# Conditional-weight residual kernel: masked weights split into three bf16 parts through DRAM scratch in half-piece steps, with hand-placed semaphores on all five engines

A Trainium2 kernel in raw Bass, reviewed for correctness before it was run.

## The reference

~~~python
import numpy as np
import jax
import jax.numpy as jnp
def _softmax(x, axis=-1):
    return jax.nn.softmax(x, axis=axis)
def _gelu(x):
    return jax.nn.gelu(x, approximate=True)
def _silu(x):
    return jax.nn.silu(x)
def _sigmoid(x):
    return jax.nn.sigmoid(x)
def _layernorm(x, axis=-1, eps=1e-05):
    m = jnp.mean(x, axis=axis, keepdims=True)
    v = jnp.var(x, axis=axis, keepdims=True)
    return (x - m) / jnp.sqrt(v + eps)
def _scatter_add(tgt, idx, src, axis=0):
    return tgt.at[idx].add(src)
def _segment_sum(src, seg, n):
    return jax.ops.segment_sum(src, seg, n)
kernel_name = 'mk_cond_resid_d1_seqx_r2_b8e4bc'
def setup_inputs(seed: int=0):
    np.random.seed(seed)
    _w = jnp.asarray
    def _rec_inputs():
        import jax
        import jax.numpy as jnp
        _rk = jax.random.key(seed)
        x = 7.22e-05 + 1 * jax.random.normal(jax.random.fold_in(_rk, 1), (128, 128, 512), jnp.float32)
        _lenS = 128 - jax.random.randint(jax.random.fold_in(_rk, 7), (128,), 0, max(1, 128 // 4) + 1, jnp.int32)
        _lenS2 = 128 - jax.random.randint(jax.random.fold_in(_rk, 8), (128,), 0, max(1, 128 // 4) + 1, jnp.int32)
        cond_8 = jax.random.uniform(jax.random.fold_in(_rk, 11), (128, 8), jnp.float32, 0.0, 0.999837)
        return (x, cond_8)
    x, cond_8 = _rec_inputs()
    def _L0_cond_setup():
        import jax, jax.numpy as jnp
        import numpy as np
        key = jax.random.key(seed)
        k1, k2, k3, k4, k5 = jax.random.split(key, 5)
        B, N, T, O, G = (32, 128, 512, 512, 8)
        x = jax.random.normal(k1, (B, N, T), dtype=jnp.float32)
        y = jax.random.uniform(k2, (B, G), dtype=jnp.float32)
        weight = jax.random.normal(k3, (G, O, T), dtype=jnp.float32) * (1.0 / np.sqrt(T))
        mask = jax.random.uniform(k4, (O, T), dtype=jnp.float32)
        bias = jax.random.normal(k5, (O,), dtype=jnp.float32)
        return {'x': x, 'y': y, 'weight': weight, 'mask': mask, 'bias': bias}
    _L0_cond_all = _L0_cond_setup()
    _L0_cond_in = {k: v for k, v in _L0_cond_all.items() if k in ('weight', 'mask', 'bias')}
    del _L0_cond_all
    return {'x': x, 'cond_8': cond_8, 'L0_cond_weight': _L0_cond_in['weight'], 'L0_cond_mask': _L0_cond_in['mask'], 'L0_cond_bias': _L0_cond_in['bias']}
def reference(x, cond_8, L0_cond_weight, L0_cond_mask, L0_cond_bias):
    import jax
    import jax.numpy as jnp
    def _L0_cond_ref(x, y, weight, mask, bias):
        import jax, jax.numpy as jnp
        import numpy as np
        masked_w = weight * mask[None, :, :]
        w_bot = jnp.einsum('bg,got->bot', y, masked_w)
        return jnp.einsum('bnt,bot->bno', x, w_bot) + bias
    x = x + _L0_cond_ref(x, cond_8, L0_cond_weight, L0_cond_mask, L0_cond_bias)
    return x
_drawn_inputs = setup_inputs
def setup_inputs(seed=0):
    import zlib
    import numpy as np
    out = dict(_drawn_inputs(seed))
    spreads = {}
    factors = {}
    for name, (base, spread) in spreads.items():
        noise = np.random.default_rng([zlib.crc32(name.encode()), seed]).standard_normal(out[name].shape)
        drawn = base * np.exp(spread * noise) if base else spread * noise
        out[name] = jnp.asarray(drawn.astype(out[name].dtype))
    for name, factor in factors.items():
        out[name] = (out[name] * factor).astype(out[name].dtype)
    return out
~~~

## The kernel

A first version; none has passed the check yet.

The kernel computes `x + einsum(x, y·(weight*mask)) + bias` on one core. Weights are masked and split into three bf16 parts in half pieces, written to a DRAM scratch, and read back with row duplication. One 96-row bf16 matmul then gives the per-batch weights at near fp32 accuracy. A second fp32 matmul applies them to x, and VectorE adds bias and residual in place over the consumed weights. The early preparation buffers live inside the not yet used half of `wbot[1]`, and preparation, stage 1 and stage 2 are interleaved by one shared task list.

~~~python
import concourse.bass as bass
from concourse import mybir
from contextlib import ExitStack
NB, NN, NT, NO, NG = 128, 128, 512, 512, 8
P = 128
BB = 32
BATCHES = NB // BB
SLICE = 128
SLICES = NO // SLICE
KT = NT // P
OJ = 2
OG = 8
CO = OG * OJ
CS = SLICE // CO
ROWS = NG * OJ
DUPS = (3, 2, 1)
PROD = sum(DUPS)
KROWS = PROD * ROWS
BANK = 512
CW = OG * P
LC = 2
RING = 4
GB = BANK // NN
GROUPS = BB // GB
UNITS = BATCHES * SLICES
CHUNKS = KT * CS
BURST = CHUNKS // GROUPS
PIECES = SLICES * KT
HW = CW // 2
HALVES = 2 * PIECES
EARLY = 16
RAW = (5, 3)
PARTS = (6, 3)
MASKS = RING
MROW = 96
START = 8
EACH = 2
S1B = 4
S2B = 2
MB = 2
Y_STEPS = 5 + 3 * OJ
X_AT = [2 + 17 * g // 10 for g in range(GROUPS)]
def cond_resid_kernel(nc: bass.Bass, x, w, mask, y, bias, spread, pick, out, scratch):
    fp32 = mybir.dt.float32
    bf16 = mybir.dt.bfloat16
    ALU = mybir.AluOpType
    ACT = mybir.ActivationFunctionType
    assert HW == BANK and BB * OJ * OG == BANK and BURST == S1B and KROWS <= MROW and MROW + CS * OJ <= P
    tasks = []
    halves = iter(range(HALVES + 2))
    def prepare(n):
        for _ in range(n):
            h = next(halves, None)
            if h is not None:
                tasks.extend((kind, j) for kind, j in (("store", h - 2), ("mask", h), ("split", h - 1))
                             if 0 <= j < HALVES)
    prepare(START)
    for k in range(KT):
        tasks += [("s1", c) for c in range(k * CS, (k + 1) * CS)]
        prepare(EACH)
    for g in range(UNITS * GROUPS):
        if g + GROUPS < UNITS * GROUPS:
            tasks += [("s1", (g + GROUPS) * BURST + c) for c in range(BURST)]
        prepare(1)
        tasks.append(("s2", g))
    ctx = ExitStack()
    with ctx:
        def sb(name, shape, dt):
            return ctx.enter_context(nc.sbuf_tensor(name, shape, dt))
        def sem(name):
            return ctx.enter_context(nc.semaphore(name))
        WB = KT * BB * SLICE
        wbot = [sb(f"wbot{i}", [P, WB], fp32) for i in range(2)]
        xs = sb("xs", [P, BB, KT, NN], fp32)
        wring = sb("wring", [P, RING, LC * CW], bf16)
        mask_sb = [wring[MROW:MROW + CS * OJ, i, :].bitcast(fp32) for i in range(MASKS)]
        small = sb("small", [P, NB * OJ], bf16)
        ydiag = small[0:KROWS, :].rearrange("p (b o) -> p b o", o=OJ)
        spread_sb = small[MROW:MROW + CS * OJ, :].bitcast(fp32)
        bias_sb = sb("bias_sb", [P, SLICES], fp32)
        def wtile(u):
            return wbot[u % 2][:, :].rearrange("p (k b o) -> p k b o", k=KT, b=BB)
        def staged(g):
            u, gg = divmod(g, GROUPS)
            return wtile(u)[:, KT - 1, gg * GB:(gg + 1) * GB, :]
        room = [WB // 2]
        def early(words):
            room[0] += words
            assert room[0] <= WB
            return wbot[1][:, room[0] - words:room[0]]
        raw = ([early(HW) for _ in range(RAW[0])],
               [sb(f"raw{i}", [P, HW], fp32)[:, :] for i in range(RAW[1])])
        parts = ([early(3 * HW // 2).bitcast(bf16).rearrange("p (j c) -> p j c", j=3) for _ in range(PARTS[0])],
                 [sb(f"parts{i}", [P, 3, HW], bf16)[:, :, :] for i in range(PARTS[1])])
        def slot(ring, h):
            late = h >= EARLY
            h0 = EARLY if late else 0
            n = len(ring[late])
            return ring[late][(h - h0) % n], h - n if h - n >= h0 else None
        y_rep = wbot[0][0:KROWS, 0:NB]
        y_rest = wbot[0][0:KROWS, NB:2 * NB]
        y_sum = wbot[0][0:KROWS, 2 * NB:4 * NB].rearrange("p (o b) -> p o b", o=OJ)
        pick_sb = wbot[0][0:KROWS, 7 * NB:7 * NB + 3 * OJ]
        y_bf = [wbot[0][0:KROWS, (4 + i) * NB:(4 + i) * NB + NB // 2].bitcast(bf16) for i in range(3)]
        ps1 = [ctx.enter_context(nc.psum_tensor(f"ps1_{i}", [P, BANK], fp32)) for i in range(S1B)]
        ps2 = [ctx.enter_context(nc.psum_tensor(f"ps2_{i}", [P, BANK], fp32)) for i in range(S2B)]
        psm = [ctx.enter_context(nc.psum_tensor(f"psm_{i}", [P, BANK], fp32)) for i in range(MB)]
        s_const = sem("s_const")
        s_raw = [sem(f"s_raw{i}") for i in range(RAW[0] + RAW[1])]
        s_mask = [sem(f"s_mask{i}") for i in range(MASKS)]
        s_mrep = sem("s_mrep")
        s_masked = sem("s_masked")
        s_w1 = sem("s_w1")
        s_rest = sem("s_rest")
        s_w2 = sem("s_w2")
        s_w3 = sem("s_w3")
        s_scr = [sem(f"s_scr{i}") for i in range(PIECES)]
        s_y = sem("s_y")
        s_wring = [sem(f"s_wring{i}") for i in range(RING)]
        s_s1 = sem("s_s1")
        s_eva = sem("s_eva")
        s_evd = sem("s_evd")
        s_x = [sem(f"s_x{i}") for i in range(GROUPS)]
        s_s2 = sem("s_s2")
        s_o = sem("s_o")
        s_out = [sem(f"s_out{i}") for i in range(2)]
        block = ctx.enter_context(nc.Block())
        def scratch_written(eng, h):
            eng.wait_ge(s_scr[h // 2], 16 * (h % 2 + 1))
        def raw_loaded(eng, h):
            late = h >= EARLY
            h0 = EARLY if late else 0
            i, turn = (h - h0) % RAW[late], (h - h0) // RAW[late]
            eng.wait_ge(s_raw[i + (RAW[0] if late else 0)], 16 * (turn + 1))
        def load_raw(eng, h):
            dst, before = slot(raw, h)
            if before is not None:
                eng.wait_ge(s_w3, before + 1)
            late = h >= EARLY
            i = (h - (EARLY if late else 0)) % RAW[late] + (RAW[0] if late else 0)
            eng.dma_start(dst, w[h // 2, :, h % 2 * HW:(h % 2 + 1) * HW]).then_inc(s_raw[i], 16)
            piece = h // 2
            if h % 2 == 0:
                if piece >= MASKS:
                    eng.wait_ge(s_mrep, 2 * (piece - MASKS + 1))
                eng.dma_start(mask_sb[piece % MASKS], mask[piece]).then_inc(s_mask[piece % MASKS], 16)
        def evacuated(eng, chunks):
            if chunks > 0:
                eng.wait_ge(s_eva, (chunks + 1) // 2)
            if chunks > 1:
                eng.wait_ge(s_evd, chunks // 2)
        def evacuate(eng, n):
            u, c = divmod(n, CHUNKS)
            k, c = divmod(c, CS)
            eng.wait_ge(s_s1, n + 1)
            if u >= 2:
                eng.wait_ge(s_s2, GROUPS * (u - 1))
                if k == KT - 1:
                    eng.wait_ge(s_out[u % 2], 16 * GROUPS * (u // 2))
            if u == 1 and k == KT // 2 and c < 2:
                for piece in range(EARLY // 2):
                    eng.wait_ge(s_scr[piece], 32)
            dst = wtile(u)[:, k, :, c * CO:(c + 1) * CO].rearrange("p b (g o) -> p g b o", o=OJ)
            src = ps1[n % S1B][:, :].rearrange("p (g b o) -> p g b o", g=OG, o=OJ)
            if n % 2 == 0:
                eng.activation(dst, src, ACT.Copy).then_inc(s_eva, 1)
            else:
                eng.tensor_copy(dst, src).then_inc(s_evd, 1)
        @block.sync
        def _(eng):
            at = 0
            for d in DUPS:
                eng.dma_start(y_rep[at:at + ROWS * d, :],
                              bass.AP(tensor=y.tensor, offset=y.offset,
                                      ap=[[NB, NG], [0, OJ * d], [1, NB]])).then_inc(s_const, 16)
                at += ROWS * d
            eng.dma_start(pick_sb, pick).then_inc(s_const, 16)
            eng.dma_start(spread_sb, spread).then_inc(s_const, 16)
            eng.dma_start(bias_sb[:, :], bias).then_inc(s_const, 16)
            def load_chunks(m):
                if m * LC >= UNITS * CHUNKS:
                    return
                u, c = divmod(m * LC, CHUNKS)
                k, c = divmod(c, CS)
                piece = (u % SLICES) * KT + k
                if u < SLICES:
                    scratch_written(eng, 2 * piece + 1)
                if m >= RING:
                    eng.wait_ge(s_s1, (m - RING + 1) * LC)
                at = 0
                for part, d in enumerate(DUPS):
                    rows = scratch[piece, part, c * ROWS:(c + LC) * ROWS, :]
                    src = bass.AP(tensor=rows.tensor, offset=rows.offset,
                                  ap=[[LC * CW, ROWS], [0, d], [1, LC * CW]])
                    eng.dma_start(wring[at:at + ROWS * d, m % RING, :], src)\
                       .then_inc(s_wring[m % RING], 16)
                    at += ROWS * d
            def load_x(batch, g):
                if batch:
                    eng.wait_ge(s_o, (SLICES * batch - 1) * GROUPS + g + 1)
                eng.dma_start(xs[:, g * GB:(g + 1) * GB, :, :], x[batch, :, g * GB:(g + 1) * GB, :, :])\
                   .then_inc(s_x[g], 16)
            for m in range(RING - 1):
                load_chunks(m)
            for kind, i in tasks:
                if kind == "s1":
                    if i % LC == 0:
                        load_chunks(i // LC + RING - 1)
                    if i < CHUNKS and i % (CHUNKS // 2) == CHUNKS // 2 - 1:
                        load_x(0, i // (CHUNKS // 2))
                if kind == "s2":
                    if i < GROUPS - 2:
                        load_x(0, i + 2)
                    for batch in range(1, BATCHES):
                        at = i - (batch * SLICES - 1) * GROUPS
                        if at in X_AT:
                            load_x(batch, X_AT.index(at))
        @block.gpsimd
        def _(eng):
            for kind, h in tasks:
                if kind == "split":
                    src, to = slot(raw, h)[0], slot(parts, h)[0]
                    eng.wait_ge(s_rest, h + 1)
                    eng.wait_ge(s_w2, h + 1)
                    eng.tensor_tensor(to[:, 2, :], src, to[:, 1, :], ALU.subtract).then_inc(s_w3, 1)
        @block.scalar
        def _(eng):
            def store_out(g):
                u, gg = divmod(g, GROUPS)
                eng.wait_ge(s_o, g + 1)
                eng.dma_start(out[u, :, gg * GB:(gg + 1) * GB, :], staged(g)).then_inc(s_out[u % 2], 16)
            for h in range(RAW[0]):
                load_raw(eng, h)
            loaded = RAW[0]
            for kind, i in tasks:
                if kind == "mask":
                    to, before = slot(parts, i)
                    if before is not None:
                        scratch_written(eng, before)
                    eng.wait_ge(s_masked, i + 1)
                    eng.activation(to[:, 0, :], slot(raw, i)[0], ACT.Copy).then_inc(s_w1, 1)
                if kind == "split":
                    eng.wait_ge(s_rest, i + 1)
                    eng.activation(slot(parts, i)[0][:, 1, :], slot(raw, i)[0], ACT.Copy).then_inc(s_w2, 1)
                if kind == "store":
                    eng.wait_ge(s_w3, i + 1)
                    eng.dma_start(scratch[i // 2].rearrange("j p c -> p j c")[:, :, i % 2 * HW:(i % 2 + 1) * HW],
                                  slot(parts, i)[0]).then_inc(s_scr[i // 2], 16)
                    while loaded < HALVES and (slot(raw, loaded)[1] is None or slot(raw, loaded)[1] <= i):
                        load_raw(eng, loaded)
                        loaded += 1
                if kind == "s1" and i % 2 == 0:
                    if i == 0:
                        eng.wait_ge(s_y, Y_STEPS)
                    evacuate(eng, i)
                if kind == "s2" and i:
                    store_out(i - 1)
            store_out(UNITS * GROUPS - 1)
            for i in range(2):
                eng.wait_ge(s_out[i], 16 * GROUPS * (UNITS // 2))
            for i in range(PIECES):
                eng.wait_ge(s_scr[i], 32)
        @block.vector
        def _(eng):
            steps = [0]
            def step(ins):
                steps[0] += 1
                ins.then_inc(s_y, 1)
                eng.wait_ge(s_y, steps[0])
            eng.wait_ge(s_const, 16 * 6)
            step(eng.tensor_copy(y_bf[0], y_rep))
            step(eng.tensor_tensor(y_rest, y_rep, y_bf[0], ALU.subtract))
            step(eng.tensor_copy(y_bf[1], y_rest))
            step(eng.tensor_tensor(y_rest, y_rest, y_bf[1], ALU.subtract))
            step(eng.tensor_copy(y_bf[2], y_rest))
            for o in range(OJ):
                step(eng.tensor_scalar(y_sum[:, o, :], y_bf[0], pick_sb[:, o:o + 1], None, ALU.mult))
                step(eng.scalar_tensor_tensor(out=y_sum[:, o, :], in0=y_bf[1],
                                              scalar=pick_sb[:, OJ + o:OJ + o + 1],
                                              in1=y_sum[:, o, :], op0=ALU.mult, op1=ALU.add))
                step(eng.scalar_tensor_tensor(out=ydiag[:, :, o], in0=y_bf[2],
                                              scalar=pick_sb[:, 2 * OJ + o:2 * OJ + o + 1],
                                              in1=y_sum[:, o, :], op0=ALU.mult, op1=ALU.add))
            assert steps[0] == Y_STEPS
            for kind, i in tasks:
                if kind == "mask":
                    src = slot(raw, i)[0]
                    raw_loaded(eng, i)
                    eng.wait_ge(s_mrep, i + 1)
                    eng.tensor_tensor(src, psm[i % MB][:, :], src, ALU.mult).then_inc(s_masked, 1)
                if kind == "split":
                    src = slot(raw, i)[0]
                    eng.wait_ge(s_masked, i + 1)
                    eng.wait_ge(s_w1, i + 1)
                    eng.tensor_tensor(src, src, slot(parts, i)[0][:, 0, :], ALU.subtract).then_inc(s_rest, 1)
                if kind == "s1" and i % 2 == 1:
                    evacuate(eng, i)
                if kind == "s2":
                    u, gg = divmod(i, GROUPS)
                    sl = u % SLICES
                    eng.wait_ge(s_s2, i + 1)
                    eng.scalar_tensor_tensor(
                        out=staged(i), in0=ps2[i % S2B][:, :].rearrange("p (b n) -> p b n", b=GB),
                        scalar=bias_sb[:, sl:sl + 1], in1=xs[:, gg * GB:(gg + 1) * GB, sl, :],
                        op0=ALU.add, op1=ALU.add).then_inc(s_o, 1)
        @block.tensor
        def _(eng):
            eng.wait_ge(s_const, 16 * 6)
            for kind, i in tasks:
                if kind == "mask":
                    piece = i // 2
                    eng.wait_ge(s_mask[piece % MASKS], 16 * (piece // MASKS + 1))
                    if i >= MB:
                        eng.wait_ge(s_masked, i - MB + 1)
                    eng.matmul(psm[i % MB][:, :], spread_sb,
                               mask_sb[piece % MASKS][:, i % 2 * HW:(i % 2 + 1) * HW],
                               start=True, stop=True).then_inc(s_mrep, 1)
                if kind == "s1":
                    m, batch = i // LC, i // CHUNKS // SLICES
                    if i == 0:
                        eng.wait_ge(s_y, Y_STEPS)
                    if i % LC == 0:
                        eng.wait_ge(s_wring[m % RING], 48 * (m // RING + 1))
                    evacuated(eng, i - S1B + 1)
                    for og in range(OG):
                        cols, row = BB * OJ, (i % LC) * CW + og * P
                        ins = eng.matmul(ps1[i % S1B][:, og * cols:(og + 1) * cols],
                                         wring[0:KROWS, m % RING, row:row + P],
                                         ydiag[:, batch * BB:(batch + 1) * BB, :]
                                         .rearrange("p b o -> p (b o)"), start=True, stop=True)
                    ins.then_inc(s_s1, 1)
                if kind == "s2":
                    u, gg = divmod(i, GROUPS)
                    if gg == 0:
                        evacuated(eng, (u + 1) * CHUNKS)
                    eng.wait_ge(s_x[gg], 16 * (u // SLICES + 1))
                    if i >= S2B:
                        eng.wait_ge(s_o, i - S2B + 1)
                    for b in range(GB):
                        for k in range(KT):
                            ins = eng.matmul(ps2[i % S2B][:, b * NN:(b + 1) * NN],
                                             wtile(u)[:, k, gg * GB + b, :], xs[:, gg * GB + b, k, :],
                                             start=(k == 0), stop=(k == KT - 1))
                    ins.then_inc(s_s2, 1)
def kernel(x, cond_8, L0_cond_weight, L0_cond_mask, L0_cond_bias):
    import numpy as np
    import concourse.bacc as bacc
    from concourse.bass_utils import run_bass_kernel_spmd
    fp32 = mybir.dt.float32
    nc = bacc.Bacc("TRN2", target_bir_lowering=False, num_devices=1, dynamic_dma_scratch_size=64)
    a = {
        "x": np.asarray(x).reshape(BATCHES, BB, NN, KT, P).transpose(0, 4, 1, 3, 2),
        "w": np.asarray(L0_cond_weight).reshape(NG, SLICES, CS // LC, LC, OG, OJ, KT, P)
        .transpose(1, 6, 2, 0, 5, 3, 4, 7).reshape(PIECES, P, CW),
        "mask": np.asarray(L0_cond_mask).reshape(SLICES, CS // LC, LC, OG, OJ, KT, P)
        .transpose(0, 5, 1, 4, 2, 3, 6).reshape(PIECES, CS * OJ, CW),
        "y": np.asarray(cond_8).T,
        "bias": np.asarray(L0_cond_bias).reshape(SLICES, SLICE).T,
    }
    spread = np.zeros((CS // LC, OJ, LC, CS // LC, NG, OJ, LC), np.float32)
    for m, o, c in np.ndindex(CS // LC, OJ, LC):
        spread[m, o, c, m, :, o, c] = 1
    a["spread"] = spread.reshape(CS * OJ, P)
    pick = np.zeros((KROWS, 3, OJ), np.float32)
    row = 0
    for dups in DUPS:
        for r in range(ROWS):
            for d in range(dups):
                pick[row, d, r % OJ] = 1
                row += 1
    a["pick"] = pick.reshape(KROWS, 3 * OJ)
    arrays, aps = {}, {}
    for name, v in a.items():
        arrays[f"in_{name}"] = v = np.ascontiguousarray(v)
        aps[name] = nc.dram_tensor(f"in_{name}", v.shape, mybir.dt.from_np(v.dtype), kind="ExternalInput").ap()
    out = nc.dram_tensor("out", (UNITS, SLICE, BB, NN), fp32, kind="ExternalOutput").ap()
    scratch = nc.dram_tensor("w_parts", (PIECES, 3, P, CW), mybir.dt.bfloat16, kind="Internal").ap()
    cond_resid_kernel(nc, aps["x"], aps["w"], aps["mask"], aps["y"], aps["bias"], aps["spread"], aps["pick"],
                      out, scratch)
    r = run_bass_kernel_spmd(nc, [arrays], core_ids=[0])
    got = r.results[0]["out"].reshape(BATCHES, SLICES, SLICE, BB, NN)
    return np.ascontiguousarray(got.transpose(0, 3, 4, 1, 2)).reshape(NB, NN, NO)
~~~

## The check

The check is the build for the chip, then a run in the instruction-level simulator with its race detector on. The run must end, and the outputs must be finite and agree with the reference within bounds. The ways it can end:

A. it passes
B. a data race: two accesses to the same memory (SBUF, PSUM or DRAM) that nothing orders, a PSUM bank conflict among them
C. a semaphore race: a wait that different increments can meet, or an increment or clear that is not ordered with a wait and can change what the wait sees
D. deadlock or hang: instructions wait on each other for ever, whether the build finds the cycle, the simulator stops, or the run times out
E. NaN or inf turns up in an output or on the way
F. wrong values: finite, but they differ from the reference by more than the check allows
G. a read of memory that was never written or still holds another tile's data, or an access out of bounds
H. the build refuses the kernel: no space, an operand or instruction that the hardware rules do not allow, or a check of the builder such as low-precision accumulation
I. the chip stops the program with an error

## The review, before the run

**Semaphores on the scratch stores (least trust).** `s_scr` has one semaphore per piece, but each piece is stored by two DMAs, one per half. Both do `.then_inc(s_scr[i // 2], 16)`.

- `scratch_written` waits for `16 * (h % 2 + 1)`. For an odd half that is 32, the full count, and is safe. For an even half it is 16 of a possible 32.
- Sync's `load_chunks` passes `2 * piece + 1`, the unit-1 guard waits for 32, and the final waits are for 32. All of these are sound.
- ScalarE's mask task passes `before`, which may be even. Each step queues store h-2, mask h, split h-1.
- Early ring, mask 6: `before` = 0 and the wait is `s_scr[0] >= 16`. ScalarE has already issued stores 0 to 4, stores 0 and 1 of them on that semaphore.
- Late ring, mask 19: `before` = 16, and store 17 was issued just ahead of the wait.
- No wait on `s_scr` separates the two issues; `s_w3` orders only the producers.
- Store 17's increments, or a mixture from both stores, can therefore meet the wait meant for store 16.
- The Trainium skill's DMA page says that completion is not FIFO per issuing engine, and that two in-flight DMAs sharing a semaphore make such a count ambiguous.
- The other DMA semaphores avoid this: `s_raw`, `s_mask` and `s_wring` are per slot, `s_x` per group, `s_out` per parity.

**Other DMA semaphores.**
- `s_wring`: three DMAs, wait 48 per turn, reload only after `s_s1`. Safe.
- `s_out[u % 2]`: the wait `16 * GROUPS * (u // 2)` equals every store of that parity issued so far. Safe.
- `s_const`: six DMAs, wait 96. Safe.
- `s_x`: reload waits for `s_o` of that group's last use. Safe.

**Buffers.**
- Early raw and parts occupy words 8192–15360 of `wbot[1]`, which is k = 2 and 3. Unit 1 first writes there at chunk 48 (ScalarE) and 49 (VectorE), and both wait for eight pieces at 32. Safe.
- The y scratch in `wbot[0]` is covered by `s_y` = 11 = `Y_STEPS`.
- `wtile(u)` reuse waits for `s_s2 >= GROUPS * (u - 1)`; k = 3 also waits for `s_out`. `staged` overwrites only its own group, after `s_s2`.
- The raw chain `s_masked`, `s_w1`, `s_rest`, `s_w2`, `s_w3` is complete, and a reload waits for `s_w3`.

**PSUM.** 4 + 2 + 2 = 8 banks. `ps1` waits for the evacuation of chunk i-4, `ps2` for `s_o >= i-1`, and `psm` for `s_masked >= i-1`. Accumulation groups in one bank run one after another, so clearing the bits harms nothing.

**Deadlock.** Piece 7's stores 14 and 15 are issued at g = 0 and 1, before the guard at g = 4. Sync loading chunk 4g+40 needs stores issued by ScalarE around g-3. x loads at offsets 2 to 13 precede their uses at 8 to 15. No cycle found.

**Layout.** w rows (m, g, oj, lc) match the spread columns and the `LC*CW` row stride. `pick` row order matches the broadcast y rows. `ps1` (g b o) matches the evacuation. Residual slice `sl` and the final transpose match.

**Space and legality.** SBUF comes to about 228,900 of 229,376 bytes per partition; tight, with the small DMA scratch. The mask matmul starts at partition 96 with K = 16, and both operands agree. The broadcast DMAs pair 3-D sources with 2-D destinations of equal size, which is a small build risk.

**Numerics.** The six kept part products give close to fp32. Mask spreading multiplies by 1 and 0. No uninitialised rows are read: matmuls use `0:KROWS` and 96–111.

Chances: A 27%, B 8%, C 52%, D 2%, E 1%, F 2%, G 1%, H 6%, I 1%.

Forecast: C.

## The result

The version failed with a semaphore race.

~~~text
SemaphoreRace: Activation (I-1524) waits for semaphore $127 s_scr8 >= 16, which can be met by Activation (I-1504) (incremented it to 16) and also by Activation (I-1518) (incremented it to 32): on hardware the wait may pass after either.
~~~

## The repair

A later version passed the same check. Against the failing version:

~~~diff
--- before.py
+++ after.py
@@ -13,8 +13,9 @@
 CO = OG * OJ
 CS = SLICE // CO
 ROWS = NG * OJ
-DUPS = (3, 2, 1)
-PROD = sum(DUPS)
+TWICE = ((0, (0, 1)), (1, (0, 1)))
+ONCE = ((0, 2), (2, 0))
+PROD = 6
 KROWS = PROD * ROWS
 BANK = 512
 CW = OG * P
@@ -28,12 +29,12 @@
 PIECES = SLICES * KT
 HW = CW // 2
 HALVES = 2 * PIECES
-EARLY = 16
+EARLY = 12
 RAW = (5, 3)
 PARTS = (6, 3)
 MASKS = RING
 MROW = 96
-START = 8
+START = 6
 EACH = 2
 S1B = 4
 S2B = 2
@@ -114,7 +115,7 @@
         s_rest = sem("s_rest")
         s_w2 = sem("s_w2")
         s_w3 = sem("s_w3")
-        s_scr = [sem(f"s_scr{i}") for i in range(PIECES)]
+        s_scr = [sem(f"s_scr{i}") for i in range(HALVES)]
         s_y = sem("s_y")
         s_wring = [sem(f"s_wring{i}") for i in range(RING)]
         s_s1 = sem("s_s1")
@@ -126,7 +127,7 @@
         s_out = [sem(f"s_out{i}") for i in range(2)]
         block = ctx.enter_context(nc.Block())
         def scratch_written(eng, h):
-            eng.wait_ge(s_scr[h // 2], 16 * (h % 2 + 1))
+            eng.wait_ge(s_scr[h], 48)
         def raw_loaded(eng, h):
             late = h >= EARLY
             h0 = EARLY if late else 0
@@ -158,8 +159,8 @@
                 if k == KT - 1:
                     eng.wait_ge(s_out[u % 2], 16 * GROUPS * (u // 2))
             if u == 1 and k == KT // 2 and c < 2:
-                for piece in range(EARLY // 2):
-                    eng.wait_ge(s_scr[piece], 32)
+                for h in range(EARLY):
+                    scratch_written(eng, h)
             dst = wtile(u)[:, k, :, c * CO:(c + 1) * CO].rearrange("p b (g o) -> p g b o", o=OJ)
             src = ps1[n % S1B][:, :].rearrange("p (g b o) -> p g b o", g=OG, o=OJ)
             if n % 2 == 0:
@@ -168,12 +169,10 @@
                 eng.tensor_copy(dst, src).then_inc(s_evd, 1)
         @block.sync
         def _(eng):
-            at = 0
-            for d in DUPS:
-                eng.dma_start(y_rep[at:at + ROWS * d, :],
+            for at in range(0, KROWS, 2 * ROWS):
+                eng.dma_start(y_rep[at:at + 2 * ROWS, :],
                               bass.AP(tensor=y.tensor, offset=y.offset,
-                                      ap=[[NB, NG], [0, OJ * d], [1, NB]])).then_inc(s_const, 16)
-                at += ROWS * d
+                                      ap=[[NB, NG], [0, 2 * OJ], [1, NB]])).then_inc(s_const, 16)
             eng.dma_start(pick_sb, pick).then_inc(s_const, 16)
             eng.dma_start(spread_sb, spread).then_inc(s_const, 16)
             eng.dma_start(bias_sb[:, :], bias).then_inc(s_const, 16)
@@ -184,17 +183,17 @@
                 k, c = divmod(c, CS)
                 piece = (u % SLICES) * KT + k
                 if u < SLICES:
+                    scratch_written(eng, 2 * piece)
                     scratch_written(eng, 2 * piece + 1)
                 if m >= RING:
                     eng.wait_ge(s_s1, (m - RING + 1) * LC)
-                at = 0
-                for part, d in enumerate(DUPS):
-                    rows = scratch[piece, part, c * ROWS:(c + LC) * ROWS, :]
-                    src = bass.AP(tensor=rows.tensor, offset=rows.offset,
-                                  ap=[[LC * CW, ROWS], [0, d], [1, LC * CW]])
-                    eng.dma_start(wring[at:at + ROWS * d, m % RING, :], src)\
-                       .then_inc(s_wring[m % RING], 16)
-                    at += ROWS * d
+                rows, row = scratch[piece, c // LC], LC * CW
+                twice = bass.AP(tensor=rows.tensor, offset=rows.offset,
+                                ap=[[row, 2 * ROWS], [0, 2], [1, row]])
+                once = bass.AP(tensor=rows.tensor, offset=rows.offset,
+                               ap=[[row, ROWS], [2 * ROWS * row, 2], [1, row]])
+                eng.dma_start(wring[0:4 * ROWS, m % RING, :], twice).then_inc(s_wring[m % RING], 16)
+                eng.dma_start(wring[4 * ROWS:KROWS, m % RING, :], once).then_inc(s_wring[m % RING], 16)
             def load_x(batch, g):
                 if batch:
                     eng.wait_ge(s_o, (SLICES * batch - 1) * GROUPS + g + 1)
@@ -244,8 +243,10 @@
                     eng.activation(slot(parts, i)[0][:, 1, :], slot(raw, i)[0], ACT.Copy).then_inc(s_w2, 1)
                 if kind == "store":
                     eng.wait_ge(s_w3, i + 1)
-                    eng.dma_start(scratch[i // 2].rearrange("j p c -> p j c")[:, :, i % 2 * HW:(i % 2 + 1) * HW],
-                                  slot(parts, i)[0]).then_inc(s_scr[i // 2], 16)
+                    for part in range(3):
+                        eng.dma_start(scratch[i // 2, :, part].rearrange("m r (c x) -> m (r c) x", c=LC)
+                                      [:, :, i % 2 * HW:(i % 2 + 1) * HW],
+                                      slot(parts, i)[0][:, part, :]).then_inc(s_scr[i], 16)
                     while loaded < HALVES and (slot(raw, loaded)[1] is None or slot(raw, loaded)[1] <= i):
                         load_raw(eng, loaded)
                         loaded += 1
@@ -258,8 +259,8 @@
             store_out(UNITS * GROUPS - 1)
             for i in range(2):
                 eng.wait_ge(s_out[i], 16 * GROUPS * (UNITS // 2))
-            for i in range(PIECES):
-                eng.wait_ge(s_scr[i], 32)
+            for h in range(HALVES):
+                scratch_written(eng, h)
         @block.vector
         def _(eng):
             steps = [0]
@@ -320,7 +321,7 @@
                     if i == 0:
                         eng.wait_ge(s_y, Y_STEPS)
                     if i % LC == 0:
-                        eng.wait_ge(s_wring[m % RING], 48 * (m // RING + 1))
+                        eng.wait_ge(s_wring[m % RING], 32 * (m // RING + 1))
                     evacuated(eng, i - S1B + 1)
                     for og in range(OG):
                         cols, row = BB * OJ, (i % LC) * CW + og * P
@@ -362,19 +363,19 @@
         spread[m, o, c, m, :, o, c] = 1
     a["spread"] = spread.reshape(CS * OJ, P)
     pick = np.zeros((KROWS, 3, OJ), np.float32)
-    row = 0
-    for dups in DUPS:
-        for r in range(ROWS):
-            for d in range(dups):
-                pick[row, d, r % OJ] = 1
-                row += 1
+    for r in range(ROWS):
+        for w_part, y_parts in TWICE:
+            for d, y_part in enumerate(y_parts):
+                pick[(w_part * ROWS + r) * 2 + d, y_part, r % OJ] = 1
+        for d, (_, y_part) in enumerate(ONCE):
+            pick[4 * ROWS + r * 2 + d, y_part, r % OJ] = 1
     a["pick"] = pick.reshape(KROWS, 3 * OJ)
     arrays, aps = {}, {}
     for name, v in a.items():
         arrays[f"in_{name}"] = v = np.ascontiguousarray(v)
         aps[name] = nc.dram_tensor(f"in_{name}", v.shape, mybir.dt.from_np(v.dtype), kind="ExternalInput").ap()
     out = nc.dram_tensor("out", (UNITS, SLICE, BB, NN), fp32, kind="ExternalOutput").ap()
-    scratch = nc.dram_tensor("w_parts", (PIECES, 3, P, CW), mybir.dt.bfloat16, kind="Internal").ap()
+    scratch = nc.dram_tensor("w_parts", (PIECES, CS // LC, 3, ROWS, LC * CW), mybir.dt.bfloat16, kind="Internal").ap()
     cond_resid_kernel(nc, aps["x"], aps["w"], aps["mask"], aps["y"], aps["bias"], aps["spread"], aps["pick"],
                       out, scratch)
     r = run_bass_kernel_spmd(nc, [arrays], core_ids=[0])
~~~

## Which parts matter

Each of these was run through the same check:

- only the part of the repair at lines 36 to 117 (from `START = 8`) of the failing version: failed with a semaphore race, as before
- only the part of the repair at lines 129 to 176 (from `eng.wait_ge(s_scr[h // 2], 16 * (h % 2 + 1))`) of the failing version: was refused by the build ("IndexError: list index out of range /   line 169, in cond_resid_kernel: @block.sync /   line 206, in _: load_chunks(i // LC + RING - 1)")
- only the part of the repair at lines 187 to 197 (from `scratch_written(eng, 2 * piece + 1)`) of the failing version: was refused by the build ("IndexError: index 3 for dimension 1 is out of range [0, 3) for [16, 3, 128, 1024]. Note bass does not support negative indexing. /   line 378, in kernel: cond_resid_kernel(nc, aps["x"], aps["w"], aps["mask"], aps["y"], aps["bias"], aps["spread"], aps["pick"], /   line 169, in cond_resid_kernel: @block.sync")
- only the part of the repair at lines 247 to 262 (from `eng.dma_start(scratch[i // 2].rearrange("j p c -> p j c")[:, :, i % 2 `) of the failing version: was refused by the build ("ValueError: Input dims and shape must have the same length. input_dims = [["m"], ["r"], ["c", "x"]], input_shape = [3, 1024] /   line 380, in kernel: cond_resid_kernel(nc, aps["x"], aps["w"], aps["mask"], aps["y"], aps["bias"], aps["spread"], aps["pick"], /   line 226, in cond_resid_kernel: @block.scalar")
- the repair without its part at lines 36 to 117 (from `START = 8`) of the failing version: was refused by the build ("IndexError: list index out of range /   line 170, in cond_resid_kernel: @block.sync /   line 207, in _: load_chunks(i // LC + RING - 1)")
- the repair without its part at lines 247 to 262 (from `eng.dma_start(scratch[i // 2].rearrange("j p c -> p j c")[:, :, i % 2 `) of the failing version: was refused by the build ("ValueError: Input dims and shape must have the same length. input_dims = [["j"], ["p"], ["c"]], input_shape = [4, 3, 16, 2048] /   line 377, in kernel: cond_resid_kernel(nc, aps["x"], aps["w"], aps["mask"], aps["y"], aps["bias"], aps["spread"], aps["pick"], /   line 225, in cond_resid_kernel: @block.scalar")

## Why

**The fault.** Each weight piece is stored to `scratch` by two DMAs, one per half, and both increment the same semaphore:

`slot(parts, i)[0]).then_inc(s_scr[i // 2], 16)`

The wait distinguishes the halves only by count:

`eng.wait_ge(s_scr[h // 2], 16 * (h % 2 + 1))`

For an odd half the wait is 32, the full total, and only both stores together reach it. For an even half it is 16 of 32. That value says which store finished only if the second store cannot count before the first has completed.

**The trip in the message.** `s_scr8` belongs to piece 8, halves 16 and 17, so only those two stores increment it.

- A wait for 16 needs an even argument to `scratch_written`, here 16. Sync passes only `2 * piece + 1`. The guard in `evacuate` and the final waits ask for 32.
- What remains is the mask task on ScalarE: `scratch_written(eng, before)`. The late `parts` ring has 3 slots and starts at `EARLY` = 16, so `before` = 16 occurs at mask 19 alone.
- `prepare` queues store h-2, mask h, split h-1. At h = 19, store 17 therefore comes before mask 19 on the same engine.

Hence I-1524 is the wait of mask 19, I-1504 is store 16 (to 16) and I-1518 is store 17 (to 32). Between issuing the two stores, ScalarE never waits on `s_scr8`. `s_w3` orders the producers of the stores, not their completion. The wait for 16 can thus be met by either store.

**What removes it.** Four changes work together:

- `s_scr` gets `HALVES` semaphores.
- The store increments `s_scr[i]`.
- `scratch_written` waits on `s_scr[h]`.
- Sync, the guard and the final waits name every half.

Each semaphore then counts one half only. The wait of 48 is the sum of that half's three DMAs, since the store is now issued once per part. No partial count is left to be met by the wrong store, so this is a cure and not a silencing.

**What the part runs show.** Lines 36 to 117 alone, which give a longer `s_scr` list and `START` = 6, still failed with a semaphore race. That fits: store and wait still used index `i // 2` and `h // 2`. The three other parts that were run alone were refused by the build, as was the repair without lines 36 to 117 or without lines 247 to 262. These refusals are index and shape mismatches between halves of the edit. They show that the parts depend on each other and say nothing about the race.

**Not part of the cure, by reading.** `TWICE`, `ONCE`, the new `pick`, the `y_rep` loads, the two-DMA `wring` load with its wait of 32, and the new `scratch` shape change the row order and the number of DMAs. `EARLY` and `START` change the buffer slots and the schedule. No run isolates them.

**Smaller repairs (not run).** By reading, one line may do: let `scratch_written` always wait for 32, since both stores of the piece it names have been issued by ScalarE before each mask task that waits. Or keep the single store DMA and the old layout with one semaphore per half. Make `s_scr` `HALVES` long, increment `s_scr[i]`, wait `s_scr[h]` for 16, and have Sync, the guard and the final loop wait for both halves.

**Not settled.** Mask 6 waits in the same form for `s_scr[0]` >= 16 after stores 0 to 4 have been issued, yet the report names `s_scr8`. Nothing shown says why the earlier wait was not named.

## On a chip

The Trainium skill ("DMA: Bandwidth & Descriptors") says a store's 16 increments come from engines that finish independently, and that two DMAs in flight on one semaphore can fill an earlier DMA's count. Mask 19's wait for 16 could then pass while store 16 still reads `to[:, 0, :]`, but the overwrite also waits for `s_masked` >= 20, behind load 19, which ScalarE issued after store 16. This rests on that page and the code; no chip run is shown.

## The review in hindsight

The review was right in letter and place. The deciding step was to test each `scratch_written` caller for parity: "For an even half it is 16 of a possible 32", followed by counting which stores ScalarE has issued by then. It named the reported trip exactly: "Late ring, mask 19: `before` = 16, and store 17 was issued just ahead of the wait."

It also checked that no wait on `s_scr` separates the two issues ("`s_w3` orders only the producers"), which rules out a wait between them that would have made the count of 16 unambiguous. It kept the waits for 32 apart as sound, and the report does not contradict that.

It listed mask 6 beside mask 19 as the same fault. By the code the two waits have the same form, but the tool named only `s_scr8`.

## What to carry to other kernels

When a transfer is cut into several DMAs, check every wait on their shared semaphore: for a wait on part of the full total, ask whether a later DMA can be issued before the earlier one is known to have completed, because its increments can then fill the count. The Trainium skill's DMA page advises one semaphore per in-flight slot, not one per stream. Changing the semaphore list alone is not enough, as the run of that part showed: the increments and the waits must use the new index too.
